# Node projection kept as three bf16 parts that TensorE reads by block offset, replacing per-chunk staging on ScalarE, with a re-divided row fetch

A Trainium2 kernel in raw Bass, reviewed for correctness before it was run.

## The reference

~~~python
import numpy as np
import jax
import jax.numpy as jnp
def _softmax(x, axis=-1):
    return jax.nn.softmax(x, axis=axis)
def _gelu(x):
    return jax.nn.gelu(x, approximate=True)
def _silu(x):
    return jax.nn.silu(x)
def _sigmoid(x):
    return jax.nn.sigmoid(x)
def _layernorm(x, axis=-1, eps=1e-05):
    m = jnp.mean(x, axis=axis, keepdims=True)
    v = jnp.var(x, axis=axis, keepdims=True)
    return (x - m) / jnp.sqrt(v + eps)
def _scatter_add(tgt, idx, src, axis=0):
    return tgt.at[idx].add(src)
def _segment_sum(src, seg, n):
    return jax.ops.segment_sum(src, seg, n)
kernel_name = 'mk_gnn_resnorm_d1_gnn_r8_8cd8c2'
def setup_inputs(seed: int=0):
    np.random.seed(seed)
    _w = jnp.asarray
    def _rec_inputs():
        import jax
        import jax.numpy as jnp
        _gk = jax.random.key(seed)
        x = -0.000202 + 1 * jax.random.normal(jax.random.fold_in(_gk, 1), (6250, 128), jnp.float32)
        _s = jax.random.randint(jax.random.fold_in(_gk, 2), (100000,), 0, 6250, jnp.int32)
        _d = jax.random.randint(jax.random.fold_in(_gk, 3), (100000,), 0, 6250, jnp.int32)
        _loop = jnp.arange(6250, dtype=jnp.int32)
        src = jnp.concatenate([_s, _d, _loop])
        dst = jnp.concatenate([_d, _s, _loop])
        _o = jnp.argsort(dst, stable=True)
        src = src[_o]
        dst = dst[_o]
        edge_attr_128 = -6.47781e-05 + 0.999943 * jax.random.normal(jax.random.fold_in(_gk, 11), (206250, 128), jnp.float32)
        return (x, src, dst, edge_attr_128)
    x, src, dst, edge_attr_128 = _rec_inputs()
    def _L0_gnn_setup():
        import jax, jax.numpy as jnp
        import numpy as np
        N_NODES = 6250
        N_EDGES = 200000
        F = 128
        UNITS = 128
        def leaky_relu2(x):
            return jnp.where(x > 0, x, 0.2 * x)
        def glorot(key, shape):
            lim = np.sqrt(6.0 / (shape[0] + shape[1]))
            return jax.random.uniform(key, shape, jnp.float32, -lim, lim)
        key = jax.random.key(seed)
        ks = jax.random.split(key, 8)
        node = jax.random.normal(ks[0], (N_NODES, F), jnp.float32)
        edge = jax.random.normal(ks[1], (N_EDGES, F), jnp.float32)
        edge_index = jax.random.randint(ks[2], (N_EDGES, 2), 0, N_NODES, jnp.int64)
        W_lin = glorot(ks[3], (F, UNITS))
        b_lin = jnp.zeros((UNITS,), jnp.float32)
        W_att = glorot(ks[4], (2 * F, UNITS))
        b_att = jnp.zeros((UNITS,), jnp.float32)
        w_alpha = glorot(ks[5], (UNITS, 1))
        return {'node': node, 'edge': edge, 'edge_index': edge_index, 'W_lin': W_lin, 'b_lin': b_lin, 'W_att': W_att, 'b_att': b_att, 'w_alpha': w_alpha}
    _L0_gnn_all = _L0_gnn_setup()
    _L0_gnn_in = {k: v for k, v in _L0_gnn_all.items() if k in ('W_lin', 'b_lin', 'W_att', 'b_att', 'w_alpha')}
    del _L0_gnn_all
    return {'x': x, 'src': src, 'dst': dst, 'edge_attr_128': edge_attr_128, 'L0_gnn_W_lin': _L0_gnn_in['W_lin'], 'L0_gnn_b_lin': _L0_gnn_in['b_lin'], 'L0_gnn_W_att': _L0_gnn_in['W_att'], 'L0_gnn_b_att': _L0_gnn_in['b_att'], 'L0_gnn_w_alpha': _L0_gnn_in['w_alpha']}
def reference(x, src, dst, edge_attr_128, L0_gnn_W_lin, L0_gnn_b_lin, L0_gnn_W_att, L0_gnn_b_att, L0_gnn_w_alpha):
    import jax
    import jax.numpy as jnp
    def _L0_gnn_ref(node, edge, edge_index, W_lin, b_lin, W_att, b_att, w_alpha):
        import jax, jax.numpy as jnp
        import numpy as np
        N_NODES = 6250
        N_EDGES = 200000
        F = 128
        UNITS = 128
        def leaky_relu2(x):
            return jnp.where(x > 0, x, 0.2 * x)
        def glorot(key, shape):
            lim = np.sqrt(6.0 / (shape[0] + shape[1]))
            return jax.random.uniform(key, shape, jnp.float32, -lim, lim)
        recv = edge_index[:, 0]
        send = edge_index[:, 1]
        n_in = node[recv]
        n_out = node[send]
        wn_out = n_out @ W_lin + b_lin
        e_ij = leaky_relu2(jnp.concatenate([n_in, n_out], axis=-1) @ W_att + b_att)
        a_ij = (e_ij @ w_alpha)[:, 0]
        seg_max = jax.ops.segment_max(a_ij, recv, num_segments=N_NODES)
        seg_max = jnp.where(jnp.isfinite(seg_max), seg_max, 0.0)
        a_exp = jnp.exp(a_ij - seg_max[recv])
        denom = jax.ops.segment_sum(a_exp, recv, num_segments=N_NODES)
        alpha = a_exp / jnp.maximum(denom[recv], 1e-12)
        n_i = jax.ops.segment_sum(alpha[:, None] * wn_out, recv, num_segments=N_NODES)
        return jax.nn.elu(n_i)
    edge_index_t = jnp.stack([src, dst], axis=1)
    x = _layernorm(x + _L0_gnn_ref(x, edge_attr_128, edge_index_t, L0_gnn_W_lin, L0_gnn_b_lin, L0_gnn_W_att, L0_gnn_b_att, L0_gnn_w_alpha), axis=-1)
    return x
_drawn_inputs = setup_inputs
def setup_inputs(seed=0):
    import zlib
    import numpy as np
    out = dict(_drawn_inputs(seed))
    spreads = {'L0_gnn_b_lin': (0.0, 0.1), 'L0_gnn_b_att': (0.0, 0.8)}
    factors = {}
    for name, (base, spread) in spreads.items():
        noise = np.random.default_rng([zlib.crc32(name.encode()), seed]).standard_normal(out[name].shape)
        drawn = base * np.exp(spread * noise) if base else spread * noise
        out[name] = jnp.asarray(drawn.astype(out[name].dtype))
    for name, factor in factors.items():
        out[name] = (out[name] * factor).astype(out[name].dtype)
    return out
~~~

## The kernel before

This version passed the check below.

Parts that the change does not touch are left out, as marked.

~~~python
from contextlib import ExitStack
import concourse.bass as bass
from concourse import mybir
F32 = mybir.dt.float32
BF16 = mybir.dt.bfloat16
I32 = mybir.dt.int32
U8 = mybir.dt.uint8
ALU = mybir.AluOpType
ACT = mybir.ActivationFunctionType
AX_X = mybir.AxisListType.X
P = 128
BIG = float(2.0 ** 100)
LOW = float(2.0 ** 90)
EPS = 1e-5
SLOPE = 0.2
def gnn_kernel(nc, x, src, dst, w_lin, b_lin, w_att, b_att, w_alpha, out):
    N, F = x.shape
    E = src.shape[0]
    NB = -(-N // P)
    TAIL = N - (NB - 1) * P
    C = 4
    CHUNK = C * P
    PER = 4
    UNIT = P
    U = 8
    R = 2 * F
    PLACE = R + 1
    W = 512
    PIECE = W // 2
    LOCAL = W.bit_length() - 1
    PHASES = LOCAL + P.bit_length() - 1
    UNIT_BITS = UNIT.bit_length() - 1
    PAD_PLACES = NB * (UNIT - 1)
    PROWS = -(-PAD_PLACES // W)
    PC = PROWS * W // P
    PAD_ROW = NB * P
    SENDER_BITS = 13
    BLOCK_BITS = SENDER_BITS + UNIT_BITS
    MARK = 1 << 30
    OPEN = 3
    SETS = OPEN + 1
    WINDOWS = W * P // UNIT
    HALVES = 2
    LEFT = HALVES * (NB - 1)
    KEPT = WINDOWS - LEFT
    NO = KEPT // PER
    LEFT_ROWS = LEFT * UNIT // W
    FULL_ROWS = P - LEFT_ROWS
    FROM = [0] + [W * P + n * FULL_ROWS * W for n in range(OPEN)]
    E_L = E - FROM[OPEN]
    ROWS_L, REST_L = E_L // W, E_L % W
    LEFT_AT = [None] + [FULL_ROWS] * (OPEN - 1) + [ROWS_L + 1]
    PADS_FROM = LEFT_AT[OPEN] + LEFT_ROWS
    NL = -(-((E_L + LEFT * UNIT + PAD_PLACES) // UNIT) // PER)
    NCHS = [NO] * OPEN + [NL]
    BEGIN = [NO * s for s in range(SETS)]
    NCH = sum(NCHS)
    EACH_LEFT = LEFT * UNIT // P
# ... lines 59 to 78 left out
    PAD_AT = ends_in[0]
    SORTED = [(starts_in[runs_of(s) - 1] + stages_of(s, runs_of(s) - 1)) % 2 for s in range(SETS)]
    PREPARING = 3
    COUNTING = 11
    PADDING = 10
    GAP = 1
    LANE_RING = 4
    ROWS_EACH = 8
    SET_ROWS = 32
    TURN = (F * 4).bit_length() - 1
    assert SET_ROWS * (SETS - 1) < P and F * 4 & F * 4 - 1 == 0
    ROW_CHUNKS = 10
    BY_ACT = 4 * ROWS_EACH
    BY_SP = UNIT - BY_ACT
    ROWS_TO = [BY_SP * n // ROW_CHUNKS for n in range(ROW_CHUNKS + 1)]
    ACT_ROWS_TO = [BY_SP + BY_ACT * n // ROW_CHUNKS for n in range(ROW_CHUNKS + 1)]
    RING_S = 2
    ROWS_AHEAD = 6
    COUNTS_S = 4
    def run_ends_of(s):
        step = PREPARING + LOCAL * (LOCAL - 1) // 4 + (COUNTING + PADDING if s == OPEN else 0)
        ends = []
        for run in range(runs_of(s)):
            step += -(-stages_of(s, run) // 2)
            ends.append(step - 1)
# ... lines 104 to 106 left out
    SORT_FROM, SORTED_AT = [None, 1], [None]
# ... lines 108 to 124 left out
    EMPTY_AT = SORTED_AT[OPEN - 1] + 3
    PADS_AT = SORT_FROM[OPEN] + PREPARING + COUNTING + LOCAL * (LOCAL - 1) // 4 + PADDING - 1
    TOTALS_AT = SORT_FROM[OPEN] + PREPARING + COUNTING + 1
    RAW_AT, LAST_AT, COUNT_AT = 12, 20, 23
# ... lines 129 to 131 left out
    GROUPS = PER
    GROUP = KEPT // GROUPS
    boundary_at = {BEGIN[s + 1] - 3: s for s in range(OPEN)}
    group_at = {BEGIN[s] + NO // GROUPS * (g + 1) + 1: (s, g) for s in range(OPEN) for g in range(GROUPS - 1)}
    X_LESS_AT = 100
# ... lines 137 to 156 left out
    QUADS = -(-NB // 4)
    PAIRS = -(-NB // 2)
    TABLE_BEFORE = [0, 1, 2, 3, 4, 5, 6, 7, 8]
    TABLE_BEHIND = {1: [9, 10], 3: [11, 12], 5: [13, 14], 6: [15], 7: [16, 17], 8: [18, 19], 9: [20, 21], 10: [22, 23]}
    TABLE_LAST = [24]
    table = nc.dram_tensor("qv_table", [(NB + 1) * P, R], F32, kind="Internal").ap()
    BYTES = R * 4
    table_bytes = table.bitcast(U8).rearrange("n r -> (n r)")
    pads_dram = nc.dram_tensor("pads", [P, PC], F32, kind="Internal").ap()
    sorted_dram = [nc.dram_tensor(f"windows{s}", [WINDOWS, UNIT], F32, kind="Internal").ap() for s in range(OPEN)]
    lanes_dram = [nc.dram_tensor(f"lane_list{s}", [P * W], BF16, kind="Internal").ap() for s in range(SETS)]
    with ExitStack() as ctx:
        def sb(name, shape, dt):
            return ctx.enter_context(nc.sbuf_tensor(name, shape, dt))
        def psum(name, shape, dt):
            return ctx.enter_context(nc.psum_tensor(name, shape, dt))
        def sem(name):
            return ctx.enter_context(nc.semaphore(name))
# ... lines 175 to 184 left out
        bias_f = sb("bias_f", [P, 3 * F], F32)
        bias_parts = sb("bias_parts", [P, 3 * F], BF16)
        w_row = sb("w_row", [P, F], F32)
        w_col = sb("w_col", [P, 1], F32)
        w_cols = sb("w_cols", [P, P], F32)
        pad_rows = sb("pad_rows", [P, R], F32)
        p_all = sb("p_all", [P, NB * F], F32)
        p_unit = sb("p_unit", [P, 2, CHUNK], F32)
        sums = sb("sums", [P, NB, F + 1], F32)
        single_at = sb("single_at", [P, 2, UNIT], I32)
        single_rows = sb("single_rows", [P, RING_S, PLACE], F32)
        keys_i = sb("keys", [P, 2, W], I32)
        keys = keys_i[:].bitcast(F32)
        rows_of = sb("rows_of", [P, W], F32)
# ... lines 199 to 254 left out
        block_at = sb("block_at", [P, max(NCHS) * PER], I32)
        lanes_all = sb("lanes_all", [P, LANE_RING, CHUNK], BF16)
        fresh = sb("fresh", [P, NCH * 2 * PER], BF16)
        peaks = sb("peaks", [P, 2 + 2 * KEPT], F32)
        lows = sb("lows", [P, 2 * KEPT], F32)
        rows = sb("rows", [P, U, C, PLACE], F32)
        onehotT = sb("onehotT", [P, 4, CHUNK], F32)
        lane_counts = sb("lane_counts", [P, 4], F32)
        leaky = sb("leaky", [P, 2, CHUNK], F32)
        sloped = sb("sloped", [P, 2, CHUNK], F32)
        growth = sb("growth", [P, 4, PER], F32)
        shrink = sb("shrink", [P, 4, PER], F32)
        spare = sb("spare", [P, 4 * CHUNK], F32)
# ... lines 268 to 275 left out
        xT = early[:, 4 * R:4 * R + 8 * P].rearrange("p (s c) -> p s c", s=2)
        elu_work = early[:, 0:NB * F].rearrange("p (b f) -> p b f", f=F)
        turned_ps = psum("turned_ps", [P, 4 * CHUNK], F32)
        aside = turned_ps[:, 0:CHUNK]
        weights_ps = turned_ps[:, CHUNK:2 * CHUNK]
        unit_sums_ps = turned_ps[:, 2 * CHUNK:4 * CHUNK].rearrange("p (i c) -> p i c", i=PER)[:, :, 0:F + 1]
        hidden_ps = psum("hidden_ps", [P, 2, CHUNK], F32)
        masked_ps = psum("masked_ps", [P, 2, CHUNK], F32)
        y_places = [turned_ps[:, 0:2 * CHUNK], turned_ps[:, 2 * CHUNK:4 * CHUNK],
                    hidden_ps[:].rearrange("p n c -> p (n c)"), masked_ps[:].rearrange("p n c -> p (n c)")]
        pair_ps = [hidden_ps[:], turned_ps[:, 2 * CHUNK:4 * CHUNK].rearrange("p (n c) -> p n c", n=2)]
        chosen = leaky[:].rearrange("p r e -> p (r e)").bitcast(BF16).rearrange("p (c n) -> p c n", c=PER)
        sender_ints = sloped[:, 0, :].bitcast(I32)
        sender_parts = sloped[:, 1, :].bitcast(BF16).rearrange("p (h n) -> p h n", h=2)
        rows_i = rows_of[:].bitcast(I32)
        kept_i = kept[:].bitcast(I32)
        p_bytes = p_all[:].bitcast(U8)
        onehotT_b = onehotT[:].bitcast(BF16).rearrange("p r (e h) -> p r e h", h=2)[:, :, :, 1]
        columns_i = columns[:].bitcast(I32)
        senders_of = senders[:].rearrange("q s (c n) -> q s n c", n=P)
        fresh_at = fresh[:].rearrange("p (u t) -> p u t", t=2)
        new_peaks_at = peaks[:, 2:].rearrange("p (u t) -> p u t", t=2)
        lows_at = lows[:].rearrange("p (u t) -> p u t", t=2)
        filled = sem("filled")
# ... lines 300 to 344 left out
        entered = sem("entered")
        lasts_ready = sem("lasts_ready")
        carry_ready = sem("carry_ready")
        xT_ps = sem("xT_ps")
        xT_ready = sem("xT_ready")
        pqv_ps = sem("pqv_ps")
        p_ready = sem("p_ready")
        p_staged = sem("p_staged")
        qv_ready = sem("qv_ready")
        qv_stored = [sem("qv_stored0"), sem("qv_stored1")]
        ones_ready = sem("ones_ready")
        pad_rows_ready = sem("pad_rows_ready")
        pad_rows_stored = sem("pad_rows_stored")
        w_cols_ready = sem("w_cols_ready")
# ... lines 359 to 390 left out
        SLICES = 7
        BY = NB // SLICES
        LEAD = 2
        FILLS = 9
        X_STEP = 4
        assert SLICES * BY == NB
        BATCHES = [(0, 2), (2, 4), (4, 6), (6, 7)]
        LAST_V = 3
        assert BATCHES[-1][1] * BY == NB
        def blocks_of(engine, k):
            s, n = place(k)
            return nc.values_load_multi_w_load_instructions(
# ... lines 403 to 411 left out
        def row_addresses(k, r, engine):
            s, row = place(k)
            return nc.values_load_multi_w_load_instructions(
                single_at[row:row + 1, s % 2, r:r + ROWS_EACH], engines=(engine,), min_val=0,
                max_val=(PAD_ROW + P - 1) * BYTES,
                skip_runtime_bounds_check_because="they are rows of the table, times the bytes of a row")[1]
        def place(k):
            s = min(k // NO, OPEN)
            return s, k - BEGIN[s]
# ... lines 421 to 424 left out
        def _(sp):
            def load_edges(s):
                whole = FULL_ROWS if 0 < s < OPEN else P if s == 0 else ROWS_L
                for side, a in enumerate((src, dst)):
                    sp.dma_start(keys_i[0:whole, side, :],
                                 a[FROM[s]:FROM[s] + whole * W].rearrange("(p c) -> p c", c=W)).then_inc(edges_in[s], 16)
                    if s == OPEN:
                        sp.dma_start(keys_i[ROWS_L:ROWS_L + 1, side, 0:REST_L],
# ... lines 433 to 445 left out
            def read_kept(s):
                sp.wait_ge(scattered, 64 * (s + 1))
                sp.dma_start(kept[0:NO, :], sorted_dram[s][0:KEPT, :].rearrange("(n c) e -> n (c e)", c=PER)).then_inc(kept_in[s], 16)
                sp.dma_start(firsts[0:GROUP, 0, :].bitcast(F32),
                             sorted_dram[s][0:KEPT, 0:1].rearrange("(g m) e -> m (g e)", m=GROUP), allow_slow_non_contiguous=True).then_inc(firsts_in[s], 16)
                following = sorted_dram[s][1:KEPT + 1, 0:1].rearrange("(g m) e -> m (g e)", m=GROUP)
                sp.dma_start(firsts[0:GROUP - 1, 1, :].bitcast(F32), following[0:GROUP - 1, :],
                             allow_slow_non_contiguous=True).then_inc(firsts_in[s], 16)
                sp.dma_start(firsts[GROUP - 1:GROUP, 1, 0:GROUPS - 1].bitcast(F32),
                             following[GROUP - 1:GROUP, 0:GROUPS - 1], allow_slow_non_contiguous=True).then_inc(firsts_in[s], 16)
            def store_lanes(s):
                sp.wait_ge(lanes_ready, s + 1)
# ... lines 458 to 504 left out
            starts = None
            def fetch_rows(k):
                nonlocal starts
                n = k // ROW_CHUNKS
# ... lines 509 to 516 left out
                for r in range(first, end):
                    if r % ROWS_EACH == 0:
                        starts = row_addresses(single_of[n], r, mybir.EngineType.SP)
                    sp.dma_start(single_rows[r:r + 1, n % RING_S, 0:R].bitcast(U8),
                                 table_bytes[bass.ds(starts[r % ROWS_EACH], BYTES)].rearrange("(a r) -> a r", a=1)
                                 ).then_inc(fetched_in(n)[0], 16)
            sp.wait_ge(qv_stored[0], 16 * (PAIRS - PAIRS // 2))
            sp.wait_ge(qv_stored[1], 16 * (PAIRS // 2))
            sp.wait_ge(pad_rows_stored, 16)
            for k in range(NCH):
# ... lines 527 to 529 left out
            for first, end in BATCHES:
                last = min(end * BY, NB - LAST_V)
                sp.wait_ge(normed_a, last)
                sp.dma_start(out[first * BY * P:last * P, :].rearrange("(b p) f -> p b f", p=P),
                             x_sb[:, first * BY:last, :]).then_inc(stored, 16)
            sp.wait_ge(normed_v, LAST_V)
            sp.dma_start(out[(NB - LAST_V) * P:(NB - 1) * P, :].rearrange("(b p) f -> p b f", p=P),
                         x_sb[:, NB - LAST_V:NB - 1, :]).then_inc(stored, 16)
            sp.dma_start(out[(NB - 1) * P:N, :], x_sb[0:TAIL, NB - 1, :]).then_inc(stored, 16)
            sp.wait_ge(qv_stored[0], 16 * (PAIRS - PAIRS // 2))
            sp.wait_ge(qv_stored[1], 16 * (PAIRS // 2))
            sp.wait_ge(stored, 16 * (len(BATCHES) + 2))
        @block.gpsimd
        def _(pool):
            g = nc.gpsimd
            g.iota(block_i[:], pattern=[[1, NB + 1]], base=0, channel_multiplier=0).then_inc(consts, 1)
            g.iota(part_i[:], pattern=[[0, 1]], base=0, channel_multiplier=1).then_inc(consts, 1)
            g.iota(pad_i[:], pattern=[[1, PC]], base=0, channel_multiplier=PC).then_inc(consts, 1)
            g.iota(window_i[:], pattern=[[1, PER]], base=0, channel_multiplier=PER).then_inc(consts, 1)
            g.iota(places_i[:], pattern=[[1, KEPT]], base=0, channel_multiplier=0).then_inc(parts_made, 1)
            pool.wait_ge(filled, 4)
            for t, one in ((identf, 1.0), (other, 0.0)):
                g.affine_select(out=t[:], in_=t[:], compare_op=ALU.not_equal, fill=one, base=0,
                                pattern=[[-1, P]], channel_multiplier=1).then_inc(consts, 1)
            pool.wait_ge(weights_in, 11 * 16)
            low, high = slice(32, 64), slice(64, 96)
# ... lines 556 to 581 left out
            scatter(0)
            pool.wait_ge(qv_stored[0], 16 * (PAIRS - PAIRS // 2))
            pool.wait_ge(qv_stored[1], 16 * (PAIRS // 2))
            pool.wait_ge(pad_rows_stored, 16)
            def gather(k):
# ... lines 587 to 602 left out
        def _(act):
            a = nc.scalar
            act.wait_ge(filled, 1)
            for part in (0, 32, 64):
                a.dma_start(bias_f[part:part + 1, 0:F], b_att.rearrange("(a d) -> a d", a=1)).then_inc(weights_in, 16)
                a.dma_start(bias_f[part:part + 1, 2 * F:3 * F], b_lin.rearrange("(a d) -> a d", a=1)).then_inc(weights_in, 16)
            a.dma_start(w_row[:], w_alpha.rearrange("d a -> a d").to_broadcast([P, F])).then_inc(weights_in, 16)
            a.dma_start(w_col[:], w_alpha).then_inc(weights_in, 16)
# ... lines 611 to 613 left out
            def copy_xT(q):
                act.wait_ge(xT_ps, q + 1)
                if q >= 2:
                    act.wait_ge(pqv_ps, 2 * q - 2)
                n = min(4, NB - 4 * q) * P
                a.activation(xT[:, q % 2, 0:n], masked_ps[:, q % 2, 0:n], ACT.Copy).then_inc(xT_ready, 1)
            def table_pair(g):
                n = min(2, NB - 2 * g)
                act.wait_ge(pqv_ps, g + 1)
                a.activation(p_all[:, 2 * g * F:(2 * g + n) * F].rearrange("p (n f) -> p n f", f=F),
                             pair_ps[g % 2][:, 0:n, 0:F], ACT.Copy).then_inc(p_ready, 1)
                if g >= 2:
                    act.wait_ge(qv_stored[g % 2], g // 2 * 16)
                a.activation(qv_out[:, g % 2, 0:n, :], pair_ps[g % 2][:, 0:n, F:3 * F], ACT.Copy).then_inc(qv_ready, 1)
                if g % 2 == 0 and g // 2 + 1 < QUADS:
                    copy_xT(g // 2 + 1)
            copy_xT(0)
            for g in TABLE_BEFORE:
                table_pair(g)
            def piece_out(s, run, from_ps, to_keys):
                phase = phase_of(run)
                if run % 2:
                    return a.activation(to_keys, from_ps, ACT.Identity)
# ... lines 637 to 643 left out
            for run in range(runs_of(0) - 1):
                for h in (0, 1):
                    act.wait_ge(turned, 2 * run + h + 1)
                    at = slice(h * PIECE, (h + 1) * PIECE)
                    piece_out(0, run, turned_ps[:, h * CHUNK:h * CHUNK + PIECE], keys[:, 1 - ends_in[run], at]).then_inc(turn_out, 1)
                for g in TABLE_BEHIND.get(run, []):
                    table_pair(g)
            def aside_copy(name, out, ps, **more):
                act.wait_ge(aside_ps, aside_no[name])
                a.activation(out, ps, ACT.Copy, **more).then_inc(aside_out, 1)
            def rows_out(s):
                if s:
                    act.wait_ge(scattered, 64 * min(s, OPEN))
                    aside_copy(("rows", s), rows_of[:], aside)
                else:
                    act.wait_ge(turned, 2 * (runs_of(0) - 1) + 1)
                    a.activation(rows_of[:], weights_ps, ACT.Copy).then_inc(aside_out, 1)
            def columns_out(s):
                aside_copy(("cols", s), columns[:].rearrange("p (c n) -> p c n", n=P)[:, :, 0:NO],
                           aside.rearrange("p (c n) -> p c n", n=P)[:, :, 0:NO])
            rows_out(0)
            for g in TABLE_LAST:
                table_pair(g)
            def stage_p(k):
                s, n = place(k)
                if n == 0:
                    act.wait_ge(blk_packed, s + 1)
                of = blocks_of(mybir.EngineType.Activation, k)
                if k >= 2:
                    act.wait_ge(hidden_done, k - 1)
                for c in range(C):
                    last = a.activation(p_unit[:, k % 2, c * F:(c + 1) * F], p_bytes[:, bass.ds(of[c], F * 4)].bitcast(F32), ACT.Copy)
                last.then_inc(p_staged, 1)
            def slope(k):
                act.wait_ge(hidden_done, k + 1)
                if k >= 2:
                    act.wait_ge(leaky_ready, k - 1)
                a.activation(sloped[:, k % 2, :], hidden_ps[:, k % 2, :], ACT.Copy, scale=SLOPE).then_inc(sloped_ready, 1)
            def weigh(k):
                if k >= 2:
# ... lines 684 to 686 left out
                for n in range(PER):
                    unit = slice(n * UNIT, (n + 1) * UNIT)
                    last = a.activation(weightsT[:, k % 2, unit], masked_ps[:, k % 2, unit], ACT.Exp,
                                        bias=peaks[:, at + 2 * n:at + 2 * n + 1])
                last.then_inc(weightsT_ready, 1)
            def lessen(k):
                act.wait_ge(growth_ready, k + 1)
                if k >= 4:
                    act.wait_ge(sums_ready, (k - 3) * PER)
                a.activation(shrink[:, k % 4, :], growth[:, k % 4, :], ACT.Exp, scale=-1.0).then_inc(shrink_ready, 1)
            def copy_weights(k):
                act.wait_ge(weights_done, k + 1)
                if k >= 2:
                    act.wait_ge(high_sums_done, k - 1)
                a.activation(weights[:, k % 2, :], weights_ps, ACT.Copy).then_inc(weights_ready, 1)
            starts = None
            def fetch_rows(k):
                nonlocal starts
                n = k // ROW_CHUNKS
                if n not in single_of:
                    return
                first, end = ACT_ROWS_TO[k % ROW_CHUNKS:k % ROW_CHUNKS + 2]
                if k % ROW_CHUNKS == 0:
                    act.wait_ge(single_ready, place(single_of[n])[0] + 1)
                    if n >= RING_S:
                        act.wait_ge(high_sums_done, single_of[n - RING_S] + 1)
                for r in range(first, end):
                    if r % ROWS_EACH == 0:
                        starts = row_addresses(single_of[n], r, mybir.EngineType.Activation)
                    a.dma_start(single_rows[r:r + 1, n % RING_S, 0:R].bitcast(U8),
                                table_bytes[bass.ds(starts[r % ROWS_EACH], BYTES)].rearrange("(a r) -> a r", a=1)
                                ).then_inc(fetched_in(n)[0], 16)
            act.wait_ge(qv_stored[0], 16 * (PAIRS - PAIRS // 2))
            act.wait_ge(qv_stored[1], 16 * (PAIRS // 2))
            act.wait_ge(pad_rows_stored, 16)
            act.wait_ge(p_ready, PAIRS)
            for k in range(2):
                stage_p(k)
            for k in range(ROWS_AHEAD):
                fetch_rows(k)
            for k in range(4):
                if k >= 2:
                    weigh(k - 2)
                slope(k)
                stage_p(k + 2)
                if k >= 2:
                    lessen(k - 2)
            copy_weights(0)
            def step(k):
                if k + 2 < NCH:
                    weigh(k + 2)
                if k + 4 < NCH:
                    slope(k + 4)
                if k + 1 < NCH:
                    copy_weights(k + 1)
                if k + 2 < NCH:
                    lessen(k + 2)
                if k + 6 < NCH:
                    stage_p(k + 6)
                fetch_rows(k + ROWS_AHEAD)
                besides(k)
            def besides(k):
                if k in turn_at:
                    s, run = turn_at[k]
                    act.wait_ge(aside_ps, aside_no["turn", (s, run)])
                    piece_out(s, run, aside, keys[:, 1 - ends_in[run], :]).then_inc(aside_out, 1)
# ... lines 753 to 774 left out
                if 0 <= b < NB:
                    at = slice(b, min(b + X_STEP, NB))
                    a.activation(x_sb[:, at, :], x_sb[:, at, :], ACT.Copy, bias=-1.0).then_inc(x_less, 1)
            def group_out(s, g):
                aside_copy(("group", (s, g)), peaks_T[0:GROUP, g, :], aside[0:GROUP, 0:P])
            for k in range(NCH):
                step(k)
            for g in range(SLICES):
                at = slice(g * BY, (g + 1) * BY)
                act.wait_ge(divided, g + 1)
                a.activation(elu_work[:, at, :], sums[:, at, 0:F], ACT.Relu, scale=-1.0).then_inc(below, 1)
                act.wait_ge(below, g + 1)
                a.activation(elu_work[:, at, :], elu_work[:, at, :], ACT.Exp, scale=-1.0).then_inc(exp_done, 1)
            for n, (first, end) in enumerate(BATCHES):
                at = slice(first * BY, end * BY)
# ... lines 790 to 796 left out
        def _(pe):
            t = nc.tensor
            pe.wait_ge(consts, 6)
            pe.wait_ge(filled, FILLS)
            pe.wait_ge(weights_in, 11 * 16)
            pe.wait_ge(bias_split, 7)
            pe.wait_ge(x_in, 32)
            def turn_x(q):
                if q >= 2:
                    pe.wait_ge(xT_ready, q - 1)
                for n in range(min(4, NB - 4 * q)):
                    mm = t.transpose(masked_ps[:, q % 2, n * P:(n + 1) * P], x_sb[:, 4 * q + n, :], identf[:])
                mm.then_inc(xT_ps, 1)
            def project(g):
                pe.wait_ge(xT_ready, g // 2 + 1)
                if g >= 2:
                    pe.wait_ge(p_ready, g - 1)
                    pe.wait_ge(qv_ready, g - 1)
                for n in range(min(2, NB - 2 * g)):
                    whole = pair_ps[g % 2][:, n, 0:3 * F]
                    at = (2 * g + n) % 4 * P
                    t.matmul(whole, xT[:, g // 2 % 2, at:at + P], w3[:], start=True, stop=False, skip_group_check=True)
                    mm = t.matmul(whole, onesb[:], bias_parts[:], start=False, stop=True, skip_group_check=True)
                mm.then_inc(pqv_ps, 1)
            def table_pair(g):
                if g % 2 == 0 and g // 2 + 1 < QUADS:
                    turn_x(g // 2 + 1)
                if g + 1 < PAIRS:
                    project(g + 1)
            turn_x(0)
            project(0)
            for g in TABLE_BEFORE:
                table_pair(g)
            for run in range(runs_of(0) - 1):
                for h in (0, 1):
                    pe.wait_ge(run_done[0], 2 * run + h + 1)
                    if run:
                        pe.wait_ge(turn_out, 2 * run + h - 1)
                    for at in range(0, PIECE, P):
                        mm = t.transpose(turned_ps[:, h * CHUNK + at:h * CHUNK + at + P],
                                         keys[:, ends_in[run], h * PIECE + at:h * PIECE + at + P], identf[:])
                    mm.then_inc(turned, 1)
                for g in TABLE_BEHIND.get(run, []):
                    table_pair(g)
            def aside_free(name):
                pe.wait_ge(aside_out, aside_no[name] - 1)
            def turn_rows(s):
# ... lines 844 to 847 left out
                for c in range(C):
                    mm = t.transpose(aside[:, c * P:(c + 1) * P], keys[:, SORTED[s], c * P:(c + 1) * P], identf[:])
                mm.then_inc(aside_ps, 1)
                if s == 0:
                    for c in range(C):
                        mm = t.transpose(weights_ps[:, c * P:(c + 1) * P], keys[:, SORTED[s], c * P:(c + 1) * P], identf[:])
                    mm.then_inc(turned, 1)
            def spread_ranks(s):
                pe.wait_ge(windowed, 7 * s + 7)
                aside_free(("order", s))
                t.matmul(aside, onesf[:], ranks[:], start=True, stop=True).then_inc(aside_ps, 1)
            def turn_kept(s):
                pe.wait_ge(kept_in[s], 16)
                aside_free(("cols", s))
                for c in range(C):
                    mm = t.transpose(aside[:, c * P:c * P + NO], kept[0:NO, c * P:(c + 1) * P], identf[0:NO, 0:NO])
                mm.then_inc(aside_ps, 1)
            def choose_senders():
                pe.wait_ge(aside_out, aside_no["rows", 0])
                pe.wait_ge(parts_made, 5)
                for c in range(PER):
                    pe.wait_ge(chosen_ready, c + 1)
                    for h in (0, 1):
                        mm = t.matmul(weights_ps[:, 0:KEPT], sender_parts[:, h, c * UNIT:(c + 1) * UNIT], chosen[:, c, 0:KEPT],
                                      start=(c == 0 and h == 0), stop=(c == PER - 1 and h == 1))
                mm.then_inc(chosen_ps, 1)
            turn_rows(0)
            spread_ranks(0)
            for g in TABLE_LAST:
                table_pair(g)
            choose_senders()
            turn_kept(0)
            def hidden(k):
                pe.wait_ge(onehotT_ready, k + 1)
                pe.wait_ge(p_staged, k + 1)
                if k >= 2:
                    pe.wait_ge(leaky_ready, k - 1)
                pe.wait_ge(gathered[k % U], come[k])
                if k in single_no:
                    pe.wait_ge(*fetched_in(single_no[k]))
                whole = hidden_ps[:, k % 2, :]
                for c in range(C):
                    unit = slice(c * P, (c + 1) * P)
                    t.matmul(whole[:, unit], rows_at_unit(k, c)[:, 0:F], identf[:], is_transpose=True,
                             start=True, stop=False, skip_group_check=True)
                    mm = t.matmul(whole[:, unit], p_unit[:, k % 2, unit], onehotT[:, k % 4, unit],
                                  start=False, stop=True, skip_group_check=True)
                mm.then_inc(hidden_done, 1)
            def mask(k):
                pe.wait_ge(leaky_ready, k + 1)
                if k >= 2:
                    pe.wait_ge(weightsT_ready, k - 1)
                whole = masked_ps[:, k % 2, :]
                t.matmul(whole, other[:], onehotT_b[:, k % 4, :], start=True, stop=False)
                t.matmul(whole, w_cols[:], leaky[:, k % 2, :], start=False, stop=True).then_inc(masked_done, 1)
            def turn_weights(k):
                pe.wait_ge(weightsT_ready, k + 1)
                if k >= 1:
                    pe.wait_ge(weights_ready, k)
                for c in range(C):
                    mm = t.transpose(weights_ps[:, c * P:(c + 1) * P], weightsT[:, k % 2, c * P:(c + 1) * P], identf[:])
                mm.then_inc(weights_done, 1)
            def unit_sums(k, first, end, done):
                pe.wait_ge(weights_ready, k + 1)
                if k >= 1:
                    pe.wait_ge(sums_ready, (k - 1) * PER + end)
                for c in range(first, end):
                    mm = t.matmul(unit_sums_ps[:, c, :], weights[:, k % 2, c * P:(c + 1) * P],
                                  rows_at_unit(k, c)[:, F:PLACE], start=True, stop=True)
                mm.then_inc(done, 1)
            def low_sums(k):
                unit_sums(k, 0, PER // 2, low_sums_done)
            def high_sums(k):
                unit_sums(k, PER // 2, PER, high_sums_done)
            pe.wait_ge(p_ready, PAIRS)
            pe.wait_ge(qv_ready, PAIRS)
            pe.wait_ge(w_cols_ready, 1)
            pe.wait_ge(ones_ready, 1)
            for k in range(5):
                if k < 4:
                    hidden(k)
# ... lines 929 to 943 left out
            def besides(k):
                if k in turn_at:
# ... lines 946 to 950 left out
                    for c in range(C):
                        mm = t.transpose(aside[:, c * P:(c + 1) * P], keys[:, ends_in[run], c * P:(c + 1) * P], identf[:])
                    mm.then_inc(aside_ps, 1)
                if k in rows_at:
                    turn_rows(rows_at[k])
# ... lines 956 to 959 left out
                if k == TOTALS_AT:
                    pe.wait_ge(counted, 2 + 2 * 10 + 1)
                    aside_free(("totals", OPEN))
                    t.matmul(aside[:, 0:NB + 1], onesf[:], all_signs[:], start=True, stop=True).then_inc(aside_ps, 1)
                if k in absent_at:
                    s = absent_at[k]
                    pe.wait_ge(lasts_ready, s + 1)
                    aside_free(("absent", s))
                    for g in range(GROUPS):
                        mm = t.matmul(aside[0:NB, 0:1], last_of[0:GROUP, g, :], onesf[0:GROUP, 0:1],
                                      start=(g == 0), stop=(g == GROUPS - 1))
                    mm.then_inc(aside_ps, 1)
                if k in group_at:
                    turn_peaks(*group_at[k])
                if k in boundary_at:
# ... lines 975 to 978 left out
                    for g in range(GROUPS):
                        t.matmul(aside[0:NB, 0:P], last_of[0:GROUP, g, :], peaks_T[0:GROUP, g, :], start=(g == 0), stop=False)
                    t.matmul(aside[0:NB, 0:P], carry[:], lows_T[:], start=False, stop=True).then_inc(aside_ps, 1)
                    pe.wait_ge(unit_block_ready, s + 1)
                    aside_free(("old", s))
                    units = NCHS[s + 1] * PER
                    t.matmul(aside[:, 0:units], lows_T[:], unit_block[:, 0:units], start=True, stop=True).then_inc(aside_ps, 1)
            def turn_peaks(s, g):
                pe.wait_ge(new_low_ready, BEGIN[s] + NO // GROUPS * (g + 1))
                aside_free(("group", (s, g)))
                t.transpose(aside[0:GROUP, 0:P], new_peaks_at[:, g * GROUP:(g + 1) * GROUP, 0], identf[:]).then_inc(aside_ps, 1)
            for k in range(NCH):
                step(k)
# ... lines 992 to 1000 left out
            for g in range(SLICES):
                pe.wait_ge(elu_ready, g + 1)
                add_up(elu_work, g, False).then_inc(summed, 1)
                if g + 1 < SLICES:
                    if g + 1 >= len(y_places):
# ... lines 1006 to 1008 left out
        def _(dve):
            v = nc.vector
            v.memset(bias_f[:], 0.0).then_inc(filled, 1)
            v.memset(x_sb[:, NB - 1, :], 0.0).then_inc(filled, 1)
            v.memset(identf[:], 0.0).then_inc(filled, 1)
            v.memset(other[:], -BIG).then_inc(filled, 1)
            v.memset(onesf[:], 1.0).then_inc(filled, 1)
            v.memset(onesb[:], 1.0).then_inc(filled, 1)
            v.memset(pad_rows[:], 0.0).then_inc(filled, 1)
            v.memset(single_rows[:, :, R:PLACE], 1.0).then_inc(filled, 1)
            v.memset(peaks[:, 0:1], 0.5 * BIG).then_inc(filled, 1)
            dve.wait_ge(consts, 4)
            v.tensor_copy(part_f[:], part_i[:]).then_inc(consts_v, 1)
            v.tensor_copy(window_no[:], window_i[:]).then_inc(consts_v, 1)
# ... lines 1023 to 1047 left out
            def pack_keys(s, packing):
                first, second = keys_i[packing, 0, :], keys_i[packing, 1, :]
                v.tensor_scalar(first, first, SENDER_BITS, MARK, ALU.logical_shift_left, ALU.bitwise_or).then_inc(prepared[s], 1)
                dve.wait_ge(prepared[s], 1)
                v.tensor_tensor(first, first, second, ALU.bitwise_or).then_inc(prepared[s], 1)
            def sign_rows(s):
                dve.wait_ge(prepared[s], 2)
# ... lines 1055 to 1062 left out
            def compare(src, dst, dist):
# ... lines 1064 to 1066 left out
                return v.tensor_tensor(outs[:, :, 1, :], a, b, ALU.max)
            def compare_mirrored(src, dst, half):
                ins, outs = [x.rearrange("p (m t d) -> p m t d", t=2, d=half) for x in (src, dst)]
                a, b = ins[:, :, 0, :], ins[:, :, 1, ::-1]
                v.tensor_tensor(outs[:, :, 0, :], a, b, ALU.min)
                return v.tensor_tensor(outs[:, :, 1, :], a, b, ALU.max)
            def find_windows(s):
# ... lines 1074 to 1076 left out
                v.tensor_reduce(limits[:, 0, :], windows, AX_X, ALU.max).then_inc(windowed, 1)
                v.tensor_reduce(limits[:, 1, :], windows, AX_X, ALU.min).then_inc(windowed, 1)
                dve.wait_ge(windowed, n + 2)
                v.tensor_scalar(limit_blocks[:], limits[:].bitcast(I32), BLOCK_BITS, 63, ALU.arith_shift_right,
# ... lines 1081 to 1562 left out
_INS = ["x", "src", "dst", "L0_gnn_W_lin", "L0_gnn_b_lin", "L0_gnn_W_att", "L0_gnn_b_att", "L0_gnn_w_alpha"]
def kernel(**inputs):
# ... lines 1565 to 1570 left out
    for name in _INS:
        a = _np.ascontiguousarray(inputs[name])
        arrays[f"in_{name}"] = a
        args.append(nc.dram_tensor(f"in_{name}", a.shape, _mybir.dt.from_np(a.dtype), kind="ExternalInput").ap())
    shape = inputs["x"].shape
    args.append(nc.dram_tensor("out_0", shape, F32, kind="ExternalOutput").ap())
# ... lines 1577 to 1580 left out
~~~

## The change

The change takes the per-chunk copy of the receiver projection (`stage_p`) off ScalarE. The projection is split once into three bf16 parts: ScalarE rounds it out of PSUM, and TensorE subtracts the high and middle parts there with a negated identity. `hidden` then reads the parts straight from SBUF at a block offset held in a register, against a one-hot that is now bf16. ScalarE's freed time goes to a larger share of the single-row fetches, issued in two pieces per step with a shorter `ROW_CHUNKS` period.

~~~diff
--- before.py
+++ after.py
@@ -86,15 +86,16 @@
     ROWS_EACH = 8
     SET_ROWS = 32
     TURN = (F * 4).bit_length() - 1
     assert SET_ROWS * (SETS - 1) < P and F * 4 & F * 4 - 1 == 0
-    ROW_CHUNKS = 10
-    BY_ACT = 4 * ROWS_EACH
+    ROW_CHUNKS = 9
+    BY_ACT = 5 * ROWS_EACH
     BY_SP = UNIT - BY_ACT
     ROWS_TO = [BY_SP * n // ROW_CHUNKS for n in range(ROW_CHUNKS + 1)]
     ACT_ROWS_TO = [BY_SP + BY_ACT * n // ROW_CHUNKS for n in range(ROW_CHUNKS + 1)]
     RING_S = 2
     ROWS_AHEAD = 6
+    ROWS_FIRST = 3
     COUNTS_S = 4
     def run_ends_of(s):
         step = PREPARING + LOCAL * (LOCAL - 1) // 4 + (COUNTING + PADDING if s == OPEN else 0)
         ends = []
@@ -187,10 +188,11 @@
         w_row = sb("w_row", [P, F], F32)
         w_col = sb("w_col", [P, 1], F32)
         w_cols = sb("w_cols", [P, P], F32)
         pad_rows = sb("pad_rows", [P, R], F32)
-        p_all = sb("p_all", [P, NB * F], F32)
-        p_unit = sb("p_unit", [P, 2, CHUNK], F32)
+        p_pair = sb("p_pair", [P, NB, 2, F], BF16)
+        p_low = sb("p_low", [P, NB, F], BF16)
+        minus = sb("minus", [P, P], BF16)
         sums = sb("sums", [P, NB, F + 1], F32)
         single_at = sb("single_at", [P, 2, UNIT], I32)
         single_rows = sb("single_rows", [P, RING_S, PLACE], F32)
         keys_i = sb("keys", [P, 2, W], I32)
@@ -257,9 +259,9 @@
         fresh = sb("fresh", [P, NCH * 2 * PER], BF16)
         peaks = sb("peaks", [P, 2 + 2 * KEPT], F32)
         lows = sb("lows", [P, 2 * KEPT], F32)
         rows = sb("rows", [P, U, C, PLACE], F32)
-        onehotT = sb("onehotT", [P, 4, CHUNK], F32)
+        onehotT = sb("onehotT", [P, 4, CHUNK], BF16)
         lane_counts = sb("lane_counts", [P, 4], F32)
         leaky = sb("leaky", [P, 2, CHUNK], F32)
         sloped = sb("sloped", [P, 2, CHUNK], F32)
         growth = sb("growth", [P, 4, PER], F32)
@@ -278,20 +280,23 @@
         turned_ps = psum("turned_ps", [P, 4 * CHUNK], F32)
         aside = turned_ps[:, 0:CHUNK]
         weights_ps = turned_ps[:, CHUNK:2 * CHUNK]
         unit_sums_ps = turned_ps[:, 2 * CHUNK:4 * CHUNK].rearrange("p (i c) -> p i c", i=PER)[:, :, 0:F + 1]
+        p_high, p_middle = p_pair[:, :, 0, :], p_pair[:, :, 1, :]
         hidden_ps = psum("hidden_ps", [P, 2, CHUNK], F32)
         masked_ps = psum("masked_ps", [P, 2, CHUNK], F32)
         y_places = [turned_ps[:, 0:2 * CHUNK], turned_ps[:, 2 * CHUNK:4 * CHUNK],
                     hidden_ps[:].rearrange("p n c -> p (n c)"), masked_ps[:].rearrange("p n c -> p (n c)")]
+        p_high, p_middle = p_pair[:, :, 0, :], p_pair[:, :, 1, :]
+        high_bytes = p_pair[:].rearrange("p n h f -> p (n h f)").bitcast(U8)
+        middle_bytes = high_bytes[:, F * 2:]
+        low_bytes = p_low[:].rearrange("p n f -> p (n f)").bitcast(U8)
         pair_ps = [hidden_ps[:], turned_ps[:, 2 * CHUNK:4 * CHUNK].rearrange("p (n c) -> p n c", n=2)]
         chosen = leaky[:].rearrange("p r e -> p (r e)").bitcast(BF16).rearrange("p (c n) -> p c n", c=PER)
         sender_ints = sloped[:, 0, :].bitcast(I32)
         sender_parts = sloped[:, 1, :].bitcast(BF16).rearrange("p (h n) -> p h n", h=2)
         rows_i = rows_of[:].bitcast(I32)
         kept_i = kept[:].bitcast(I32)
-        p_bytes = p_all[:].bitcast(U8)
-        onehotT_b = onehotT[:].bitcast(BF16).rearrange("p r (e h) -> p r e h", h=2)[:, :, :, 1]
         columns_i = columns[:].bitcast(I32)
         senders_of = senders[:].rearrange("q s (c n) -> q s n c", n=P)
         fresh_at = fresh[:].rearrange("p (u t) -> p u t", t=2)
         new_peaks_at = peaks[:, 2:].rearrange("p (u t) -> p u t", t=2)
@@ -347,10 +352,14 @@
         carry_ready = sem("carry_ready")
         xT_ps = sem("xT_ps")
         xT_ready = sem("xT_ready")
         pqv_ps = sem("pqv_ps")
-        p_ready = sem("p_ready")
-        p_staged = sem("p_staged")
+        minus_ready = sem("minus_ready")
+        high_ready = sem("high_ready")
+        middle_ready = sem("middle_ready")
+        low_ready = sem("low_ready")
+        high_off = sem("high_off")
+        middle_off = sem("middle_off")
         qv_ready = sem("qv_ready")
         qv_stored = [sem("qv_stored0"), sem("qv_stored1")]
         ones_ready = sem("ones_ready")
         pad_rows_ready = sem("pad_rows_ready")
@@ -616,18 +625,26 @@
                 if q >= 2:
                     act.wait_ge(pqv_ps, 2 * q - 2)
                 n = min(4, NB - 4 * q) * P
                 a.activation(xT[:, q % 2, 0:n], masked_ps[:, q % 2, 0:n], ACT.Copy).then_inc(xT_ready, 1)
+            def part_of_p(g, part):
+                n = min(2, NB - 2 * g)
+                return a.activation(part[:, 2 * g:2 * g + n, :], pair_ps[g % 2][:, 0:n, 0:F], ACT.Copy)
             def table_pair(g):
                 n = min(2, NB - 2 * g)
                 act.wait_ge(pqv_ps, g + 1)
-                a.activation(p_all[:, 2 * g * F:(2 * g + n) * F].rearrange("p (n f) -> p n f", f=F),
-                             pair_ps[g % 2][:, 0:n, 0:F], ACT.Copy).then_inc(p_ready, 1)
+                part_of_p(g, p_high).then_inc(high_ready, 1)
                 if g >= 2:
                     act.wait_ge(qv_stored[g % 2], g // 2 * 16)
                 a.activation(qv_out[:, g % 2, 0:n, :], pair_ps[g % 2][:, 0:n, F:3 * F], ACT.Copy).then_inc(qv_ready, 1)
+                act.wait_ge(high_off, g + 1)
+                part_of_p(g, p_middle).then_inc(middle_ready, 1)
                 if g % 2 == 0 and g // 2 + 1 < QUADS:
                     copy_xT(g // 2 + 1)
+                act.wait_ge(middle_off, g + 1)
+                part_of_p(g, p_low).then_inc(low_ready, 1)
+            act.wait_ge(consts, 6)
+            a.activation(minus[:], identf[:], ACT.Copy, scale=-1.0).then_inc(minus_ready, 1)
             copy_xT(0)
             for g in TABLE_BEFORE:
                 table_pair(g)
             def piece_out(s, run, from_ps, to_keys):
@@ -663,18 +680,8 @@
                            aside.rearrange("p (c n) -> p c n", n=P)[:, :, 0:NO])
             rows_out(0)
             for g in TABLE_LAST:
                 table_pair(g)
-            def stage_p(k):
-                s, n = place(k)
-                if n == 0:
-                    act.wait_ge(blk_packed, s + 1)
-                of = blocks_of(mybir.EngineType.Activation, k)
-                if k >= 2:
-                    act.wait_ge(hidden_done, k - 1)
-                for c in range(C):
-                    last = a.activation(p_unit[:, k % 2, c * F:(c + 1) * F], p_bytes[:, bass.ds(of[c], F * 4)].bitcast(F32), ACT.Copy)
-                last.then_inc(p_staged, 1)
             def slope(k):
                 act.wait_ge(hidden_done, k + 1)
                 if k >= 2:
                     act.wait_ge(leaky_ready, k - 1)
@@ -699,15 +706,16 @@
                 if k >= 2:
                     act.wait_ge(high_sums_done, k - 1)
                 a.activation(weights[:, k % 2, :], weights_ps, ACT.Copy).then_inc(weights_ready, 1)
             starts = None
-            def fetch_rows(k):
+            def fetch_rows(k, from_nth=0, to_nth=UNIT):
                 nonlocal starts
                 n = k // ROW_CHUNKS
                 if n not in single_of:
                     return
                 first, end = ACT_ROWS_TO[k % ROW_CHUNKS:k % ROW_CHUNKS + 2]
-                if k % ROW_CHUNKS == 0:
+                first, end = first + from_nth, min(end, first + to_nth)
+                if k % ROW_CHUNKS == 0 and from_nth == 0:
                     act.wait_ge(single_ready, place(single_of[n])[0] + 1)
                     if n >= RING_S:
                         act.wait_ge(high_sums_done, single_of[n - RING_S] + 1)
                 for r in range(first, end):
@@ -718,33 +726,28 @@
                                 ).then_inc(fetched_in(n)[0], 16)
             act.wait_ge(qv_stored[0], 16 * (PAIRS - PAIRS // 2))
             act.wait_ge(qv_stored[1], 16 * (PAIRS // 2))
             act.wait_ge(pad_rows_stored, 16)
-            act.wait_ge(p_ready, PAIRS)
-            for k in range(2):
-                stage_p(k)
             for k in range(ROWS_AHEAD):
                 fetch_rows(k)
             for k in range(4):
                 if k >= 2:
                     weigh(k - 2)
                 slope(k)
-                stage_p(k + 2)
                 if k >= 2:
                     lessen(k - 2)
             copy_weights(0)
             def step(k):
                 if k + 2 < NCH:
                     weigh(k + 2)
+                fetch_rows(k + ROWS_AHEAD, 0, ROWS_FIRST)
                 if k + 4 < NCH:
                     slope(k + 4)
                 if k + 1 < NCH:
                     copy_weights(k + 1)
                 if k + 2 < NCH:
                     lessen(k + 2)
-                if k + 6 < NCH:
-                    stage_p(k + 6)
-                fetch_rows(k + ROWS_AHEAD)
+                fetch_rows(k + ROWS_AHEAD, ROWS_FIRST)
                 besides(k)
             def besides(k):
                 if k in turn_at:
                     s, run = turn_at[k]
@@ -809,21 +812,31 @@
                 mm.then_inc(xT_ps, 1)
             def project(g):
                 pe.wait_ge(xT_ready, g // 2 + 1)
                 if g >= 2:
-                    pe.wait_ge(p_ready, g - 1)
+                    pe.wait_ge(low_ready, g - 1)
                     pe.wait_ge(qv_ready, g - 1)
                 for n in range(min(2, NB - 2 * g)):
                     whole = pair_ps[g % 2][:, n, 0:3 * F]
                     at = (2 * g + n) % 4 * P
                     t.matmul(whole, xT[:, g // 2 % 2, at:at + P], w3[:], start=True, stop=False, skip_group_check=True)
                     mm = t.matmul(whole, onesb[:], bias_parts[:], start=False, stop=True, skip_group_check=True)
                 mm.then_inc(pqv_ps, 1)
+            def take_off(g, part):
+                for n in range(min(2, NB - 2 * g)):
+                    mm = t.matmul(pair_ps[g % 2][:, n, 0:F], minus[:], part[:, 2 * g + n, :],
+                                  start=False, stop=True, skip_group_check=True)
+                return mm
             def table_pair(g):
                 if g % 2 == 0 and g // 2 + 1 < QUADS:
                     turn_x(g // 2 + 1)
                 if g + 1 < PAIRS:
                     project(g + 1)
+                pe.wait_ge(high_ready, g + 1)
+                take_off(g, p_high).then_inc(high_off, 1)
+                pe.wait_ge(middle_ready, g + 1)
+                take_off(g, p_middle).then_inc(middle_off, 1)
+            pe.wait_ge(minus_ready, 1)
             turn_x(0)
             project(0)
             for g in TABLE_BEFORE:
                 table_pair(g)
@@ -877,10 +890,13 @@
                 table_pair(g)
             choose_senders()
             turn_kept(0)
             def hidden(k):
+                s, n = place(k)
+                if n == 0:
+                    pe.wait_ge(blk_packed, s + 1)
+                of = blocks_of(mybir.EngineType.PE, k)
                 pe.wait_ge(onehotT_ready, k + 1)
-                pe.wait_ge(p_staged, k + 1)
                 if k >= 2:
                     pe.wait_ge(leaky_ready, k - 1)
                 pe.wait_ge(gathered[k % U], come[k])
                 if k in single_no:
@@ -889,17 +905,23 @@
                 for c in range(C):
                     unit = slice(c * P, (c + 1) * P)
                     t.matmul(whole[:, unit], rows_at_unit(k, c)[:, 0:F], identf[:], is_transpose=True,
                              start=True, stop=False, skip_group_check=True)
-                    mm = t.matmul(whole[:, unit], p_unit[:, k % 2, unit], onehotT[:, k % 4, unit],
+                    t.matmul(whole[:, unit], high_bytes[:, bass.ds(of[c], F * 2)].bitcast(BF16), onehotT[:, k % 4, unit],
+                             start=False, stop=False, skip_group_check=True)
+                    t.matmul(whole[:, unit], middle_bytes[:, bass.ds(of[c], F * 2)].bitcast(BF16), onehotT[:, k % 4, unit],
+                             start=False, stop=False, skip_group_check=True)
+                    half = nc.s_assert_within(of[c] >> 1, 0, (NB - 1) * F * 2,
+                                              skip_runtime_bounds_check_because="they are numbers of blocks, below NB, times F * 2")
+                    mm = t.matmul(whole[:, unit], low_bytes[:, bass.ds(half, F * 2)].bitcast(BF16), onehotT[:, k % 4, unit],
                                   start=False, stop=True, skip_group_check=True)
                 mm.then_inc(hidden_done, 1)
             def mask(k):
                 pe.wait_ge(leaky_ready, k + 1)
                 if k >= 2:
                     pe.wait_ge(weightsT_ready, k - 1)
                 whole = masked_ps[:, k % 2, :]
-                t.matmul(whole, other[:], onehotT_b[:, k % 4, :], start=True, stop=False)
+                t.matmul(whole, other[:], onehotT[:, k % 4, :], start=True, stop=False)
                 t.matmul(whole, w_cols[:], leaky[:, k % 2, :], start=False, stop=True).then_inc(masked_done, 1)
             def turn_weights(k):
                 pe.wait_ge(weightsT_ready, k + 1)
                 if k >= 1:
@@ -918,9 +940,9 @@
             def low_sums(k):
                 unit_sums(k, 0, PER // 2, low_sums_done)
             def high_sums(k):
                 unit_sums(k, PER // 2, PER, high_sums_done)
-            pe.wait_ge(p_ready, PAIRS)
+            pe.wait_ge(low_ready, PAIRS)
             pe.wait_ge(qv_ready, PAIRS)
             pe.wait_ge(w_cols_ready, 1)
             pe.wait_ge(ones_ready, 1)
             for k in range(5):
~~~

## The check

The check is the build for the chip, then a run in the instruction-level simulator with its race detector on. The run must end, and the outputs must be finite and agree with the reference within bounds. The ways it can end:

A. it passes
B. a data race: two accesses to the same memory (SBUF, PSUM or DRAM) that nothing orders, a PSUM bank conflict among them
C. a semaphore race: a wait that different increments can meet, or an increment or clear that is not ordered with a wait and can change what the wait sees
D. deadlock or hang: instructions wait on each other for ever, whether the build finds the cycle, the simulator stops, or the run times out
E. NaN or inf turns up in an output or on the way
F. wrong values: finite, but they differ from the reference by more than the check allows
G. a read of memory that was never written or still holds another tile's data, or an access out of bounds
H. the build refuses the kernel: no space, an operand or instruction that the hardware rules do not allow, or a check of the builder such as low-precision accumulation
I. the chip stops the program with an error

## The review, before the run

**Table build: PSUM banks (highest risk).** `pair_ps[g % 2][:, n, :]` is one 2 KiB bank per block, with P in columns 0:F and Q|V in F:3F. ScalarE in `table_pair(g)` runs in this order:
- `part_of_p(g, p_high).then_inc(high_ready, 1)`
- the `qv_stored` wait
- `a.activation(qv_out[...], pair_ps[g % 2][:, 0:n, F:3 * F], ...)`
- only then the `high_off` wait

TensorE does `pe.wait_ge(high_ready, g + 1)` followed by `take_off(g, p_high)`, which writes `pair_ps[g % 2][:, n, 0:F]`.

`high_ready` is raised before the Q|V read, and TensorE waits for no `qv_ready` of pair g there. In `project(g)` the wait is `qv_ready, g - 1`, which covers pair g-2 only. So a TensorE write and a ScalarE read of the same bank, on the same 128 partitions, have no order between them. The bytes are disjoint (0:128 against 128:384), but the Trainium skill's PSUM page makes the collision a matter of bank and quadrant, disjoint columns included.

For g >= 2 the `qv_stored` wait can push the Q|V read later still, so the gap is open-ended. In the old version TensorE rewrote these banks only after both `p_ready` and `qv_ready`.

The older code avoids this pattern elsewhere. Run halves sit at `h * CHUNK` in separate banks. `turn_rows(0)` transposes the same data into both `aside` and `weights_ps`. `low_sums` and `high_sums` split by bank. The second subtraction is safe: `middle_ready` follows the Q|V copy on ScalarE.

**PSUM accumulation.** `project` sets the bits of 384 columns with `start=True`. `take_off` uses `start=False` on columns 0:F, and no other `start=True` touches that bank until `project(g+2)`, which waits for `low_ready` and `qv_ready`. So it adds `-part`.

**Deadlock in the table.** `project(g+1)` needs low part g-1, which needs `middle_off` g, given at the end of TensorE's `table_pair(g-1)`. `copy_xT` sits before the `middle_off` wait, and its `turn_x` was issued earlier. Pair 24 has n = 1; its subtractions follow `spread_ranks(0)`, and ScalarE's `rows_out(0)` comes before its own pair 24. No cycle was found. Each new semaphore has one producer and 25 increments, or 1 for `minus_ready`.

**`minus`.** It is written after `consts` reaches 6 and read after `minus_ready`. It is a negated identity, exact in bf16.

**Offsets.** `of[c]` is block * 512. The high part is at n*512, the middle part at n*512+256, and the low part at `of[c] >> 1` = n*256. The last middle read ends at 48*512+512 = 49*512, the buffer's end. The low part ends at 49*256.

**`block_at`.** TensorE waits `blk_packed, s + 1` at the first chunk of each set. Before, it waited for this indirectly through `p_staged`. `SET_ROWS` suggests a separate partition row per set.

**Row fetch.** `BY_SP` = 88, a multiple of 8, so ScalarE's first row reloads `starts`. Its 40 rows over 9 steps are 4 or 5 each. The two calls take the first 3 and the rest, with no gap or repeat. The wait is made once, in the `from_nth == 0` call. The definition of `single_of` is not shown. A period of 9 trims by one step the slack in `high_sums_done, single_of[n - RING_S] + 1`, which leaves a small hang risk.

**Space.** SBUF grows by 12544 + 256 - 4096 - 4096 = 4608 bytes per partition. The full total is not visible.

**Numerics.** Three 8-bit significands cover fp32 to about its last bit. The one-hot is exact in bf16, and the sums stay in fp32. `other` was already multiplied with a bf16 view of the one-hot.

**Least trusted place:** `take_off(g, p_high)` released by `high_ready` while the Q|V copy of the same bank is still to come.

A 0.19, B 0.66, C 0.02, D 0.04, E 0.01, F 0.02, G 0.01, H 0.04, I 0.01

Forecast: B

## The result

The version failed with a data race.

~~~text
PsumBankConflict: PSUM bank conflict (core 0): PE WRITE(hidden_ps) and the earlier Activation READ(hidden_ps) both use PSUM bank 4, partitions 0-31, and nothing orders them: the earlier instruction is Activation instruction #15 and engine PE is only synchronized with Activation instructions through #14. Two engines may not access one 2048-byte PSUM bank within the same 32-partition quadrant at the same time, reads included and whether or not their bytes overlap (here partitions 0-127 on Activation and 0-127 on PE): the bank is one single-ported RAM per partition and the hardware does not arbitrate. On trn2 the NEFF runs to completion and NRT reports TRAINIUM_NC_ERROR_TYPE_PSUM_COLLISION (NRT_EXEC_COMPLETED_WITH_ERR, code 1004), a colliding read can return corrupted data and a colliding Activation or DVE write is mostly dropped; measured for every pairing of a PE write, an Activation read or write and a DVE read or write in one block, clean across quadrants and across banks. Order the two with a semaphore wait, or put them on different banks. (neuron-cc's scheduler fences such pairs, in a pass concourse does not run; Tile serializes the accesses to each PSUM bank.)
Prior Instruction I-19512 : ACT Activation out=[dt.float32@rows_set:[[8224, 128], [1, 512]]] in=[dt.float32@hidden_ps_set+128:[[1024, 128], [512, 2], [1, 256]], 0, 1, 0] func=ActivationFunctionType.Copy  update:S[qv_ready]++1
Current Instruction I-32278 :  PE Matmult wait:S[high_ready]>=1 out=[dt.float32@hidden_ps_set:[[1024, 128], [1, 128]]] in=[dt.bfloat16@p_pair_set:[[12544, 128], [1, 128]], dt.bfloat16@minus_set:[[128, 128], [1, 128]]] start_tensor_calc=False stop_tensor_calc=True tile_size=(128, 128) tile_position=(0, 0) 
~~~

## The repair

A later version passed the same check. Against the failing version:

~~~diff
--- before.py
+++ after.py
@@ -826,18 +826,19 @@
                     mm = t.matmul(pair_ps[g % 2][:, n, 0:F], minus[:], part[:, 2 * g + n, :],
                                   start=False, stop=True, skip_group_check=True)
                 return mm
             def table_pair(g):
                 if g % 2 == 0 and g // 2 + 1 < QUADS:
                     turn_x(g // 2 + 1)
                 if g + 1 < PAIRS:
                     project(g + 1)
                 pe.wait_ge(high_ready, g + 1)
+                pe.wait_ge(qv_ready, g + 1)
                 take_off(g, p_high).then_inc(high_off, 1)
                 pe.wait_ge(middle_ready, g + 1)
                 take_off(g, p_middle).then_inc(middle_off, 1)
             pe.wait_ge(minus_ready, 1)
             turn_x(0)
             project(0)
             for g in TABLE_BEFORE:
                 table_pair(g)
             for run in range(runs_of(0) - 1):
~~~

## Why

**The fault.** In `table_pair(g)` TensorE can begin to write into a PSUM bank that ScalarE has still to read.

ScalarE runs these in program order:
- `part_of_p(g, p_high).then_inc(high_ready, 1)` reads columns 0:F of `pair_ps[g % 2]`.
- `a.activation(qv_out[:, g % 2, 0:n, :], pair_ps[g % 2][:, 0:n, F:3 * F], ACT.Copy).then_inc(qv_ready, 1)` reads columns F:3F of the same banks.
- `act.wait_ge(high_off, g + 1)` comes only after that.

TensorE does `pe.wait_ge(high_ready, g + 1)` and then `take_off(g, p_high)`, whose matmuls write `pair_ps[g % 2][:, n, 0:F]`. The wait covers the first ScalarE read and not the second. ScalarE's later wait on `high_off` does not help, because the Q|V read precedes it and TensorE does not wait for that read before this write.

**How the message arises.** The PE instruction carries `wait:S[high_ready]>=1`. The wait is for `g + 1`, so this is `g = 0`. Its output starts at offset 0 of `hidden_ps` and its SBUF part at offset 0 of `p_pair`, so `n = 0`.

`pair_ps[0]` is `hidden_ps[:]`. `turned_ps` is 4 × 512 fp32, or four banks, which agrees with `hidden_ps` starting at bank 4.

The ScalarE instruction reads `hidden_ps_set+128` with `[512, 2], [1, 256]`, which is columns 128 to 383 of both banks, and it updates `qv_ready`. It is Activation instruction #15, and TensorE is synchronized through #14. That fits the high-part copy directly before it.

The bytes are disjoint: TensorE writes columns 0 to 127 and ScalarE reads 128 to 383. The conflict is over the bank and its partitions, not over an address.

**Why the old code passed this point.** There TensorE first rewrote a pair's bank in `project(g)`, after both `p_ready` and `qv_ready` had reached `g - 1`. The new `project(g)` still waits for `qv_ready, g - 1`, but that guards the reuse of the bank two pairs later. The subtraction is a new writer in the middle of the pair's life, and it was ordered against one of the two readers.

**The repair.** It adds one line, `pe.wait_ge(qv_ready, g + 1)`, before `take_off(g, p_high)`. `qv_ready` is incremented once per pair by the Q|V copy itself, so the value `g + 1` means that this pair's copy is complete. The subtraction is then ordered after both reads.

This cures the fault, since it is a true completion wait on the conflicting instruction. It adds no cycle: ScalarE issues the Q|V copy of pair `g` before it waits for `high_off` of pair `g`, so reaching `qv_ready` does not depend on this subtraction. The repaired version ended its run.

The second subtraction needed nothing. `middle_ready` is raised by a ScalarE copy that follows the Q|V copy.

**What has nothing to do with it.** The block offsets into `p_pair` and `p_low`, the bf16 `onehotT`, `minus`, `ROW_CHUNKS`, `BY_ACT` and the split `fetch_rows` all stayed as they were, and the repaired version passed.

**Not settled.** The check reported one pair of instructions, from `g = 0`. The same code runs for every `g`, so the later pairs lacked the order too, but no message shows them. The runs do not show the time lost now that the first subtraction can no longer overlap the Q|V copy.

## On a chip

It would probably do harm: the Trainium skill's PSUM page measures a TensorE write against a ScalarE read on one bank and quadrant, disjoint columns included, as raising `PSUM_COLLISION` (status 1004) with mostly wrong data in the colliding read, which here would put bad Q|V rows into the table. The page's cases were made to overlap in time; whether these two instructions overlap on every run was not run on a chip.

## The review in hindsight

The forecast was right and named the cause and the place. The deciding step was to list ScalarE's order in `table_pair(g)` and set it against TensorE's waits: "`high_ready` is raised before the Q|V read, and TensorE waits for no `qv_ready` of pair g there." It then treated the clash as one of bank and quadrant, so the disjoint columns 0:128 and 128:384 did not clear it.

It also checked which pair the existing wait covers: `qv_ready, g - 1` in `project(g)` speaks of pair g-2. Without that count, the presence of a `qv_ready` wait nearby could have passed for cover.

The remark that the `qv_stored` wait can widen the gap for g >= 2 is true of the code, but the fault did not need it. The report comes from g = 0, where the two ScalarE reads are adjacent.

The smaller doubts, on space and on the slack of the row ring, were closed by the repaired version, which passed with those lines unchanged.

## What to carry to other kernels

When a change adds a new writer to a PSUM bank in the middle of that bank's use, list every access to the bank by other engines, reads and writes, whatever columns they touch, and find the wait that orders the new write before or after each of them. A semaphore raised by the first of two reads says nothing of the second, even when both are on one engine and adjacent. Work out which trip an existing wait covers before counting it: a wait that guards reuse two trips later does not guard the current trip.
